# A change to a kernel

A Trainium2 kernel in Tile for eight cores. Each change is traced through the code before it is run; then its result is given, and at the end why.

## The reference

~~~python
import numpy as np
import jax
import jax.numpy as jnp
def _softmax(x, axis=-1):
    return jax.nn.softmax(x, axis=axis)
def _gelu(x):
    return jax.nn.gelu(x, approximate=True)
def _silu(x):
    return jax.nn.silu(x)
def _sigmoid(x):
    return jax.nn.sigmoid(x)
def _layernorm(x, axis=-1, eps=1e-05):
    m = jnp.mean(x, axis=axis, keepdims=True)
    v = jnp.var(x, axis=axis, keepdims=True)
    return (x - m) / jnp.sqrt(v + eps)
def _scatter_add(tgt, idx, src, axis=0):
    return tgt.at[idx].add(src)
def _segment_sum(src, seg, n):
    return jax.ops.segment_sum(src, seg, n)
kernel_name = 'mk_adj_preln_d2_adj_r2_f7a256'
def setup_float32(seed: int=0):
    np.random.seed(seed)
    _w = jnp.asarray
    def _rec_inputs():
        import jax
        import jax.numpy as jnp
        _gk = jax.random.key(0)
        x = 7.22e-05 + 1 * jax.random.normal(jax.random.fold_in(_gk, 1), (4096, 512), jnp.float32)
        _a = jax.random.bernoulli(jax.random.fold_in(_gk, 2), 0.00195312, (4096, 4096))
        _a = jnp.logical_or(_a, jnp.swapaxes(_a, -1, -2))
        _a = jnp.logical_or(_a, jnp.eye(4096, dtype=bool))
        _af = _a.astype(jnp.float32)
        adj = _af
        return (x, adj)
    x, adj = _rec_inputs()
    def _L0_gnn_setup():
        import jax, jax.numpy as jnp
        import numpy as np
        N = 4096
        D = 512
        key = jax.random.key(0)
        ks = jax.random.split(key, 13)
        w_scale = 1.0 / np.sqrt(D)
        inp = {'query': jax.random.normal(ks[0], (N, D), dtype=jnp.float32), 'key': jax.random.normal(ks[1], (N, D), dtype=jnp.float32), 'value': jax.random.normal(ks[2], (N, D), dtype=jnp.float32), 'adj_matrix': jax.random.randint(ks[3], (N, N), 0, 2).astype(jnp.float32), 'Wq': jax.random.normal(ks[4], (D, D), dtype=jnp.float32) * w_scale, 'bq': jax.random.normal(ks[5], (D,), dtype=jnp.float32) * 0.01, 'Wk': jax.random.normal(ks[6], (D, D), dtype=jnp.float32) * w_scale, 'bk': jax.random.normal(ks[7], (D,), dtype=jnp.float32) * 0.01, 'Wv': jax.random.normal(ks[8], (D, D), dtype=jnp.float32) * w_scale, 'bv': jax.random.normal(ks[9], (D,), dtype=jnp.float32) * 0.01, 'Wm': jax.random.normal(ks[10], (D, D), dtype=jnp.float32) * w_scale, 'bm': jax.random.normal(ks[11], (D,), dtype=jnp.float32) * 0.01}
        return inp
    _L0_gnn_all = _L0_gnn_setup()
    _L0_gnn_in = {k: v for k, v in _L0_gnn_all.items() if k in ('key', 'value', 'Wq', 'bq', 'Wk', 'bk', 'Wv', 'bv', 'Wm', 'bm')}
    del _L0_gnn_all
    def _L1_gnn_setup():
        import jax, jax.numpy as jnp
        import numpy as np
        N = 4096
        IN_FEATURES = 512
        OUT_FEATURES = 512
        key = jax.random.key(0)
        k_x, k_adj, k_w, k_b = jax.random.split(key, 4)
        x = jax.random.normal(k_x, (N, IN_FEATURES), dtype=jnp.float32)
        adj = jax.random.uniform(k_adj, (N, N), dtype=jnp.float32)
        stdv = 1.0 / np.sqrt(OUT_FEATURES)
        weight = jax.random.uniform(k_w, (IN_FEATURES, OUT_FEATURES), dtype=jnp.float32, minval=-stdv, maxval=stdv)
        bias = jax.random.uniform(k_b, (OUT_FEATURES,), dtype=jnp.float32, minval=-stdv, maxval=stdv)
        return {'x': x, 'adj': adj, 'weight': weight, 'bias': bias}
    _L1_gnn_all = _L1_gnn_setup()
    _L1_gnn_in = {k: v for k, v in _L1_gnn_all.items() if k in ('weight', 'bias')}
    del _L1_gnn_all
    return {'x': x, 'adj': adj, 'L0_gnn_key': _L0_gnn_in['key'], 'L0_gnn_value': _L0_gnn_in['value'], 'L0_gnn_Wq': _L0_gnn_in['Wq'], 'L0_gnn_bq': _L0_gnn_in['bq'], 'L0_gnn_Wk': _L0_gnn_in['Wk'], 'L0_gnn_bk': _L0_gnn_in['bk'], 'L0_gnn_Wv': _L0_gnn_in['Wv'], 'L0_gnn_bv': _L0_gnn_in['bv'], 'L0_gnn_Wm': _L0_gnn_in['Wm'], 'L0_gnn_bm': _L0_gnn_in['bm'], 'L1_gnn_weight': _L1_gnn_in['weight'], 'L1_gnn_bias': _L1_gnn_in['bias']}
def reference_float32(x, adj, L0_gnn_key, L0_gnn_value, L0_gnn_Wq, L0_gnn_bq, L0_gnn_Wk, L0_gnn_bk, L0_gnn_Wv, L0_gnn_bv, L0_gnn_Wm, L0_gnn_bm, L1_gnn_weight, L1_gnn_bias):
    import jax
    import jax.numpy as jnp
    def _L0_gnn_ref(query, key, value, adj_matrix, Wq, bq, Wk, bk, Wv, bv, Wm, bm):
        import jax, jax.numpy as jnp
        import numpy as np
        N = 4096
        D = 512
        q = query @ Wq.T + bq
        k = key @ Wk.T + bk
        v = value @ Wv.T + bv
        scale = q.shape[0] ** 0.5
        scores = jnp.einsum('nd,md->nm', q, k) / scale
        adj_scores = scores * adj_matrix
        adj_scores = jnp.where(jnp.abs(adj_scores) < 1e-05, -1000000000.0, adj_scores)
        prob = jax.nn.softmax(adj_scores, axis=-1)
        x = jnp.einsum('nm,md->nd', prob, v)
        return x @ Wm.T + bm
    def _L1_gnn_ref(x, adj, weight, bias):
        import jax, jax.numpy as jnp
        import numpy as np
        N = 4096
        IN_FEATURES = 512
        OUT_FEATURES = 512
        support = jnp.matmul(x, weight)
        output = jnp.matmul(adj, support)
        return output + bias
    h = jnp.maximum(_layernorm(x, axis=-1), 0.0)
    x = x + _L0_gnn_ref(h, L0_gnn_key, L0_gnn_value, adj, L0_gnn_Wq, L0_gnn_bq, L0_gnn_Wk, L0_gnn_bk, L0_gnn_Wv, L0_gnn_bv, L0_gnn_Wm, L0_gnn_bm)
    h = jnp.maximum(_layernorm(x, axis=-1), 0.0)
    x = x + _L1_gnn_ref(h, adj, L1_gnn_weight, L1_gnn_bias)
    return x
_drawn_inputs = setup_float32
def setup_float32(seed=0):
    import zlib
    import numpy as np
    out = dict(_drawn_inputs(seed))
    spreads = {}
    factors = {'L0_gnn_bq': 64.0,
     'L0_gnn_bk': 64.0,
     'L0_gnn_bv': 5.008,
     'L0_gnn_bm': 4.352,
     'L1_gnn_bias': 8.0}
    for name, (base, spread) in spreads.items():
        noise = np.random.default_rng([zlib.crc32(name.encode()), seed]).standard_normal(out[name].shape)
        drawn = base * np.exp(spread * noise) if base else spread * noise
        out[name] = jnp.asarray(drawn.astype(out[name].dtype))
    for name, factor in factors.items():
        out[name] = (out[name] * factor).astype(out[name].dtype)
    return out
def setup_inputs():
    return {k: jnp.asarray(v).astype(jnp.bfloat16) for k, v in setup_float32(0).items()}
def reference(**inputs):
    out = reference_float32(**{k: v.astype(jnp.float32) for k, v in inputs.items()})
    return jax.tree.map(lambda v: v.astype(jnp.bfloat16), out)
~~~

## The kernel

This version passes the check below. Lines that stand in the diff are not repeated here, as marked.

~~~python
from contextlib import ExitStack
import concourse.bass as bass
import concourse.tile as tile
from concourse import mybir
from concourse.masks import make_identity
# ... lines 6 to 21 stand in the diff
    out_d = outs[0]
    pid = nc.partition_id()
    def rows(ap):
        return ap.rearrange("(q r j) d -> q r j d", q=4, r=16, j=64)
    with (
        tc.tile_pool(name="const", bufs=1) as const,
        tc.tile_pool(name="big", bufs=1) as big,
        tc.psum_pool(name="psA", bufs=4) as psA,
        tc.psum_pool(name="psV", bufs=2) as psV,
        tc.psum_pool(name="psT", bufs=2) as psT,
# ... lines 32 to 53 stand in the diff
        def evac(out, in_):
            evac_n[0] += 1
            if evac_n[0] % 2:
# ... lines 57 to 161 stand in the diff
                    nc.tensor.transpose(
# ... lines 163 to 171 stand in the diff
                for k in range(4):
# ... lines 173 to 233 stand in the diff
                    av[:, bass.ds(pid * 2 + rr, 1), :, q * 1024 : q * 1024 + 1024].rearrange(
# ... lines 235 to 304 stand in the diff
            sl = work.tile([128, 512], BF, name="supl")
# ... lines 306 to 356 stand in the diff
~~~

## The check

Each version is built for the chip and then run in the instruction-level simulator with its race detector on. The run must end, and the outputs must be finite and agree with the reference within bounds. A version can fail by a data race, a semaphore race, a deadlock, NaN or inf, wrong values, a read of memory that it has not written, or a refusal by the build. The simulator fills memory that was never written with NaN and refuses most reads of bytes that still belong to an earlier tile. Tile gives a tile its slot at its first write; tiles of one tag take their slots in the order in which the code first writes them, while other ready work may be reordered; a deadlock over slots is found when the kernel is built.

## Change 1, to the kernel above

~~~diff
--- before.py
+++ after.py
@@ -6,16 +6,16 @@
 BF = mybir.dt.bfloat16
 F32 = mybir.dt.float32
 U32 = mybir.dt.uint32
+U16 = mybir.dt.uint16
 ALU = mybir.AluOpType
 ACT = mybir.ActivationFunctionType
 GROUPS = [list(range(8))]
 DOWN = 1e-9
 S0 = DOWN / 64.0
-EPS = 1.40625 * 2.0**-47
-assert EPS < 1e-5 * DOWN < EPS + 2.0**-54
+THR = 1e-5 * DOWN
 def input_shard_spec():
     cores = ("core_a", "core_b", "hbm")
-    return {"L0_gnn_key": (cores, None), "L0_gnn_Wk": (None, cores), "L0_gnn_Wm": (cores, None)}
+    return {"L0_gnn_Wm": (cores, None)}
 def kernel(tc, ins, outs):
     nc = tc.nc
     x_d, adj_d = ins["x"], ins["adj"]
@@ -32,22 +32,23 @@
         ExitStack() as ctx,
     ):
         ctx.enter_context(tc.manual_schedule(engines={mybir.EngineType.PE, mybir.EngineType.SP}))
-        keyT = big.tile([128, 8, 2048], BF, name="keyT", offset=0)
-        VW = [big.tile([128, 8, 512], BF, name=f"VW{s}", offset=32768 + s * 8192) for s in range(4)]
+        keyT = [big.tile([128, 8, 512], BF, name=f"keyT{q}", offset=q * 8192) for q in range(4)]
+        val = [big.tile([128, 8, 2, 512], BF, name=f"val{h}", offset=32768 + h * 16384) for h in range(2)]
+        warm = const.tile([128, 512], BF, name="lb")
+        nc.vector.memset(warm[:], 0.0)
         ident = const.tile([128, 128], BF, name="ident")
         make_identity(nc, ident[:])
         ones = const.tile([1, 128], BF, name="ones")
         nc.gpsimd.memset(ones[:], 1.0)
-        mhalf = const.tile([128, 1], F32, name="mhalf")
+        mhalf = const.tile([128, 4], F32, name="mhalf")
         nc.gpsimd.memset(mhalf[:], -0.5)
         qkT = const.tile([128, 4, 512], BF, name="qkT")
         xb = const.tile([128, 4, 512], BF, name="xb")
-        xf = const.tile([128, 4, 512], BF, name="xf")
-        lb = const.tile([128, 512], BF, name="lb")
         wl = const.tile([128, 4, 512], BF, name="wl")
+        W2g = const.tile([128, 8, 320], BF, name="W2g")
+        brow = const.tile([1, 1024], BF, name="brow")
         c_s = const.tile([128, 4], F32, name="c_s")
         bqk_s = const.tile([128, 4], F32, name="bqk_s")
-        u_b = const.tile([128, 4], BF, name="u_b")
         def mm(ps, lhsT, rhs, start, stop):
             nc.tensor.matmul(ps, lhsT, rhs, start=start, stop=stop)
         evac_n = [0]
@@ -57,105 +58,122 @@
                 nc.scalar.copy(out, in_)
             else:
                 nc.vector.tensor_copy(out, in_)
-        def layernorm_relu(pool, xin, h_out):
-            st = pool.tile([128, 6], F32, name="ln_st")
-            nc.vector.bn_stats(st[:], xin)
-            mv = pool.tile([128, 2], F32, name="ln_mv")
-            nc.vector.bn_aggr(mv[:], st[:])
-            ve = pool.tile([128, 1], F32, name="ln_ve")
-            nc.vector.tensor_scalar(ve[:], mv[:, 1:2], 1e-5, None, ALU.add)
-            rs = pool.tile([128, 1], F32, name="ln_rs")
-            nc.gpsimd.tensor_tensor(rs[:], ve[:], mhalf[:], ALU.pow)
-            nm = pool.tile([128, 1], F32, name="ln_nm")
-            nc.vector.scalar_tensor_tensor(nm[:], mv[:, 0:1], -1.0, rs[:], ALU.mult, ALU.mult)
-            nc.scalar.activation(h_out, xin, ACT.Relu, bias=nm[:], scale=rs[:])
+        def transposes(src):
+            ps = psT.tile([128, 512], BF, name="tp")
+            for a in range(4):
+                nc.tensor.transpose(ps[:, a * 128 : a * 128 + 128], src[:, a * 128 : a * 128 + 128], ident[:])
+            return ps
         work = ctx.enter_context(tc.tile_pool(name="work", bufs=2))
-        wqp = ctx.enter_context(tc.tile_pool(name="wqp", bufs=6))
         av = rows(adj_d)
         def load_adj(t):
             rr, par = divmod(t, 2)
-            a = work.tile([128, 4096], BF, name="adj")
+            a = work.tile([128, 4096], BF, name="adj", bufs=3)
+            if t == 1:
+                nc.gpsimd.tensor_copy(a[0:1, 0:2], kTl[3][0:1, 0:2])
             for q in range(4):
                 nc.sync.dma_start(
                     a[q * 32 : q * 32 + 32, :],
                     av[q, bass.ds(pid * 2 + rr, 1), :, :].rearrange("r (j u) m -> j u (r m)", u=2)[:, par, :],
                 )
             return a
-        with (
-            tc.tile_pool(name="head", bufs=1) as hp,
-            tc.tile_pool(name="hwork", bufs=2) as hw,
-        ):
-            Mg = hp.tile([128, 8, 320], BF, name="Mg")
-            W2g = hp.tile([128, 8, 320], BF, name="W2g")
-            with tc.collective(
-                replica_groups=GROUPS, shared_outs=[Mg[:], W2g[:], keyT[:]] + [v[:] for v in VW], sems=7
-            ) as cc:
-                kt = hp.tile([128, 4, 512], BF, name="kt")
-                nc.sync.dma_start(kt[:], ins["L0_gnn_key"].rearrange("(a p) d -> p a d", p=128))
+        def load_val(engine, h):
+            v = rows(ins["L0_gnn_value"])
+            for q in range(4):
+                engine.dma_start(
+                    val[h][q * 32 : q * 32 + 32, :, :, :].rearrange("p r u d -> p r (u d)"),
+                    v[q, 8 * h : 8 * h + 8, :, :].rearrange("r (j u) d -> j r (u d)", u=2),
+                )
+        with tc.tile_pool(name="head", bufs=1) as hp:
+            with tc.collective(replica_groups=GROUPS, shared_outs=[k[:] for k in keyT] + [W2g[:]], sems=5) as cc:
+                kt = hp.tile([128, 1, 4, 512], BF, name="kt")
+                nc.sync.dma_start(
+                    kt[:], ins["L0_gnn_key"].rearrange("(q i k) d -> k i q d", q=4, i=8)[:, bass.ds(pid, 1), :, :]
+                )
                 wq = hp.tile([128, 4, 512], BF, name="wq")
-                wk = hp.tile([128, 4, 64], BF, name="wk")
+                wk = hp.tile([128, 4, 512], BF, name="wk")
                 wv = hp.tile([128, 4, 512], BF, name="wv")
                 wm = hp.tile([64, 512], BF, name="wm")
-                nc.scalar.dma_start(wk[:], ins["L0_gnn_Wk"].rearrange("(p k) d -> p k d", p=128))
-                nc.scalar.dma_start(wq[:], ins["L0_gnn_Wq"].rearrange("(p k) d -> p k d", p=128))
+                for w_, n in ((wq, "L0_gnn_Wq"), (wk, "L0_gnn_Wk"), (wv, "L0_gnn_Wv")):
+                    nc.scalar.dma_start(w_[:], ins[n].rearrange("(p k) d -> p k d", p=128))
                 vecs = hp.tile([128, 3, 4], BF, name="vecs")
                 for n, b in enumerate(["L0_gnn_bq", "L0_gnn_bk", "L0_gnn_bv"]):
                     nc.gpsimd.dma_start(vecs[:, n, :], ins[b].rearrange("(p k) -> p k", p=128))
-                brow = hp.tile([1, 1024], BF, name="brow")
                 nc.gpsimd.dma_start(brow[:, 0:512], ins["L0_gnn_bm"].rearrange("(a p) -> a p", a=1))
                 nc.gpsimd.dma_start(brow[:, 512:1024], ins["L1_gnn_bias"].rearrange("(a p) -> a p", a=1))
-                xt = hp.tile([128, 2, 1024], BF, name="xt")
-                vt = hp.tile([128, 2, 1024], BF, name="vt")
-                for dst, src in ((xt, x_d), (vt, ins["L0_gnn_value"])):
-                    v = rows(src)
-                    for q in range(4):
-                        nc.sync.dma_start(
-                            dst[q * 32 : q * 32 + 32, :, :],
-                            v[q, bass.ds(pid * 2, 2), :, :].rearrange("r (j u) d -> j r (u d)", u=2),
+                xv = rows(x_d)
+                for q in range(4):
+                    nc.sync.dma_start(
+                        xb[q * 32 : q * 32 + 32, :, :].rearrange("p (r u) d -> p r (u d)", u=2),
+                        xv[q, bass.ds(pid * 2, 2), :, :].rearrange("r (j u) d -> j r (u d)", u=2),
+                    )
+                nc.sync.dma_start(wm[:], ins["L0_gnn_Wm"][:, :])
+                adjs = [load_adj(0)]
+                def bcast(sem, dst, src):
+                    inc = cc.remote_dma_broadcast_einops(dst, src, remote_sem=cc.sems[sem], repeat="R p f -> S p R f")
+                    cc.wait_inc(cc.sems[sem], inc, acquire=[dst])
+                ps = psA.tile([128, 512], F32, name="sc")
+                for k in range(8):
+                    mm(ps[:], warm[:, 0:128], warm[:], True, True)
+                kTl = []
+                for q in range(4):
+                    ps = transposes(kt[:, 0, q, :])
+                    k_ = hp.tile([128, 512], BF, name=f"kTl{q}")
+                    evac(k_[:], ps[:])
+                    bcast(q, keyT[q][:], k_[:])
+                    kTl.append(k_)
+                st = hp.tile([128, 4, 6], F32, name="st")
+                mv = hp.tile([128, 4, 2], F32, name="mv")
+                for t in range(4):
+                    nc.vector.bn_stats(st[:, t, :], xb[:, t, :])
+                for t in range(4):
+                    nc.vector.bn_aggr(mv[:, t, :], st[:, t, :])
+                ve = hp.tile([128, 4], F32, name="ve")
+                nc.vector.tensor_scalar(ve[:], mv[:, :, 1], 1e-5, None, ALU.add)
+                rs = hp.tile([128, 4], F32, name="rs")
+                nc.gpsimd.tensor_tensor(rs[:], ve[:], mhalf[:], ALU.pow)
+                nm = hp.tile([128, 4], F32, name="nm")
+                nc.vector.scalar_tensor_tensor(nm[:], mv[:, :, 0], -1.0, rs[:], ALU.mult, ALU.mult)
+                h = []
+                for t in range(4):
+                    h_ = hp.tile([128, 512], BF, name=f"h{t}")
+                    if t % 2:
+                        nc.scalar.activation(h_[:], xb[:, t, :], ACT.Relu, bias=nm[:, t : t + 1], scale=rs[:, t : t + 1])
+                    else:
+                        nc.vector.tensor_scalar(
+                            h_[:], xb[:, t, :], rs[:, t : t + 1], nm[:, t : t + 1], ALU.mult, ALU.add
                         )
-                    if dst is xt:
-                        nc.sync.dma_start(wm[:], ins["L0_gnn_Wm"][:, :])
-                        nc.sync.dma_start(wv[:], ins["L0_gnn_Wv"].rearrange("(p k) d -> p k d", p=128))
-                xtv = xt[:].rearrange("p r (u d) -> p (r u) d", u=2)
-                vtv = vt[:].rearrange("p r (u d) -> p (r u) d", u=2)
-                adjs = [load_adj(0), load_adj(1)]
-                def bcast(sem, dst, src):
-                    return cc.remote_dma_broadcast_einops(dst, src, remote_sem=cc.sems[sem], repeat="R p f -> S p R f")
-                kTl = hp.tile([128, 4, 512], BF, name="kTl")
-                kinc = 0
-                for db in range(4):
-                    ps = psT.tile([128, 512], BF, name="tp")
+                    h.append(h_)
+                M = hp.tile([128, 4, 512], BF, name="M")
+                for a in range(4):
+                    ps = psA.tile([128, 512], F32, name="sc")
+                    for k in range(4):
+                        mm(ps[:], wq[:, k, a * 128 : a * 128 + 128], wk[:, k, :], k == 0, k == 3)
+                    evac(M[:, a, :], ps[:])
+                u_b = hp.tile([128, 4], BF, name="u_b")
+                psu = psV.tile([128, 512], F32, name="pv")
+                for g, w_ in ((0, wk), (1, wq)):
                     for a in range(4):
-                        nc.tensor.transpose(ps[:, a * 128 : a * 128 + 128], kt[:, a, db * 128 : db * 128 + 128], ident[:])
-                    evac(kTl[:, db, :], ps[:])
-                kinc = bcast(0, keyT[:], kTl[:].rearrange("p a b -> p (a b)"))
-                ml = hp.tile([128, 320], BF, name="ml")
-                nc.gpsimd.memset(ml[:, 256:320], 0.0)
-                ps = psA.tile([128, 512], F32, name="sc")
-                for a in range(4):
-                    for k in range(4):
-                        mm(ps[:, a * 64 : a * 64 + 64], wq[:, k, a * 128 : a * 128 + 128], wk[:, k, :], k == 0, k == 3)
-                for k in range(4):
-                    mm(ps[0:1, 256:320], vecs[:, 0, k : k + 1], wk[:, k, :], k == 0, k == 3)
-                nc.vector.tensor_copy(ml[:, 0:256], ps[:, 0:256])
-                nc.vector.tensor_copy(ml[0:1, 256:320], ps[0:1, 256:320])
-                inc = bcast(1, Mg[:], ml[:])
-                cc.wait_inc(cc.sems[1], inc, acquire=[Mg[:]])
-                bB = hp.tile([128, 8, 128], BF, name="bB")
-                nc.vector.tensor_copy(bB[:, 0:4, :], vecs[:, 0, :].unsqueeze(2).to_broadcast([128, 4, 128]))
-                psu = psV.tile([128, 512], F32, name="pv")
-                for a in range(4):
-                    for k in range(4):
-                        mm(psu[:, a : a + 1], wq[:, k, a * 128 : a * 128 + 128], vecs[:, 1, k : k + 1], k == 0, k == 3)
-                nc.vector.tensor_copy(u_b[:], psu[:, 0:4])
+                        for k in range(4):
+                            mm(
+                                psu[:, g * 4 + a : g * 4 + a + 1],
+                                w_[:, k, a * 128 : a * 128 + 128],
+                                vecs[:, g, k : k + 1],
+                                k == 0,
+                                k == 3,
+                            )
+                nc.vector.tensor_scalar(bqk_s[:], psu[:, 0:4], S0, None, ALU.mult)
+                nc.vector.tensor_copy(u_b[:], psu[:, 4:8])
+                bB = hp.tile([128, 4, 128], BF, name="bB")
+                nc.vector.tensor_copy(bB[:], vecs[:, 0, :].unsqueeze(2).to_broadcast([128, 4, 128]))
                 hT = hp.tile([128, 4, 512], BF, name="hT")
                 for t in range(4):
-                    h = hw.tile([128, 512], BF, name="h")
-                    layernorm_relu(hw, xtv[:, t, :], h[:])
-                    ps = psT.tile([128, 512], BF, name="tp")
-                    for a in range(4):
-                        nc.tensor.transpose(ps[:, a * 128 : a * 128 + 128], h[:, a * 128 : a * 128 + 128], ident[:])
-                    evac(hT[:, :, t * 128 : t * 128 + 128], ps[:].rearrange("p (a n) -> p a n", a=4))
+                    ps = transposes(h[t][:])
+                    dst = hT[:, :, t * 128 : t * 128 + 128]
+                    src = ps[:].rearrange("p (a n) -> p a n", a=4)
+                    if t % 2:
+                        nc.scalar.activation(dst, src, ACT.Relu)
+                    else:
+                        nc.vector.tensor_scalar(dst, src, 0.0, None, ALU.max)
                 wmT = hp.tile([128, 4, 64], BF, name="wmT")
                 ps = psT.tile([128, 512], BF, name="tp")
                 for k in range(4):
@@ -163,9 +181,24 @@
                         ps[:, k * 64 : k * 64 + 64], wm[:].rearrange("o (p k) -> o p k", k=4)[:, :, k], ident[0:64, 0:64]
                     )
                 nc.vector.tensor_copy(wmT[:], ps[:, 0:256].rearrange("p (k o) -> p k o", k=4))
+                for kb in range(4):
+                    ps = psA.tile([128, 512], F32, name="sc")
+                    for a in range(4):
+                        mm(ps[:], M[:, a, kb * 128 : kb * 128 + 128], hT[:, a, :], a == 0, a == 3)
+                    if kb % 2:
+                        nc.vector.tensor_scalar(qkT[:, kb, :], ps[:], S0, bqk_s[:, kb : kb + 1], ALU.mult, ALU.add)
+                    else:
+                        nc.scalar.activation(qkT[:, kb, :], ps[:], ACT.Identity, bias=bqk_s[:, kb : kb + 1], scale=S0)
+                psc = psV.tile([128, 512], F32, name="pv")
+                for t in range(4):
+                    for a in range(4):
+                        mm(psc[:, t : t + 1], hT[:, a, t * 128 : t * 128 + 128], u_b[:, a : a + 1], a == 0, False)
+                    for k in range(4):
+                        mm(psc[:, t : t + 1], bB[:, k, :], vecs[:, 1, k : k + 1], False, k == 3)
+                nc.vector.tensor_scalar(c_s[:], psc[:, 0:4], S0, None, ALU.mult)
                 w2l = hp.tile([128, 320], BF, name="w2l")
                 nc.gpsimd.memset(w2l[:, 256:320], 0.0)
-                ps = psA.tile([128, 512], F32, name="sc")
+                ps = psV.tile([128, 512], F32, name="pv")
                 for a in range(4):
                     for k in range(4):
                         mm(ps[:, a * 64 : a * 64 + 64], wv[:, k, a * 128 : a * 128 + 128], wmT[:, k, :], k == 0, k == 3)
@@ -173,61 +206,19 @@
                     mm(ps[0:1, 256:320], vecs[:, 2, k : k + 1], wmT[:, k, :], k == 0, k == 3)
                 nc.vector.tensor_copy(w2l[:, 0:256], ps[:, 0:256])
                 nc.vector.tensor_copy(w2l[0:1, 256:320], ps[0:1, 256:320])
-                inc = bcast(2, W2g[:], w2l[:])
-                cc.wait_inc(cc.sems[2], inc, acquire=[W2g[:]])
-                M = hp.tile([128, 4, 512], BF, name="M")
-                nc.vector.tensor_copy(
-                    M[:].rearrange("p a (R c) -> p R a c", R=8), Mg[:, :, 0:256].rearrange("p R (a c) -> p R a c", a=4)
-                )
-                bqrow = hp.tile([1, 512], BF, name="bqrow")
-                nc.vector.tensor_copy(bqrow[:].rearrange("p (R c) -> p R c", R=8), Mg[0:1, :, 256:320])
-                psu = psV.tile([128, 512], F32, name="pv")
-                for kb in range(4):
-                    mm(psu[:, kb : kb + 1], bqrow[:, kb * 128 : kb * 128 + 128], ones[:, 0:1], True, True)
-                nc.vector.tensor_scalar(bqk_s[:], psu[:, 0:4], S0, None, ALU.mult)
-                for kb in range(4):
-                    ps = psA.tile([128, 512], F32, name="sc")
-                    for a in range(4):
-                        mm(ps[:], M[:, a, kb * 128 : kb * 128 + 128], hT[:, a, :], a == 0, a == 3)
-                    nc.scalar.activation(qkT[:, kb, :], ps[:], ACT.Identity, bias=bqk_s[:, kb : kb + 1], scale=S0)
-                psc = psV.tile([128, 512], F32, name="pv")
-                for t in range(4):
-                    for a in range(4):
-                        mm(psc[:, t : t + 1], hT[:, a, t * 128 : t * 128 + 128], u_b[:, a : a + 1], a == 0, False)
-                    for k in range(4):
-                        mm(psc[:, t : t + 1], bB[:, k, :], vecs[:, 1, k : k + 1], False, k == 3)
-                nc.vector.tensor_scalar(c_s[:], psc[:, 0:4], S0, None, ALU.mult)
-                vwl = hp.tile([128, 4, 512], BF, name="vwl")
-                for s in range(4):
-                    ps = psT.tile([128, 512], BF, name="tp")
-                    for a in range(4):
-                        nc.tensor.transpose(ps[:, a * 128 : a * 128 + 128], vtv[:, s, a * 128 : a * 128 + 128], ident[:])
-                    vTt = hw.tile([128, 512], BF, name="vTt")
-                    evac(vTt[:], ps[:])
-                    ps2 = psA.tile([128, 512], F32, name="sc")
-                    for a in range(4):
-                        mm(ps2[:], vTt[:, a * 128 : a * 128 + 128], W2g[:, :, a * 64 : a * 64 + 64], a == 0, a == 3)
-                    evac(vwl[:, s, :], ps2[:])
-                    bcast(3 + s, VW[s][:], vwl[:, s, :])
-                cc.wait_inc(cc.sems[0], kinc, acquire=[keyT[:]])
-                for s in range(4):
-                    cc.wait_inc(cc.sems[3 + s], kinc, acquire=[VW[s][:]])
-                ps = psV.tile([128, 512], F32, name="pv")
-                mm(ps[:], ones[:], W2g[0:1, :, 256:320], True, False)
-                mm(ps[:], ones[:], brow[:, 0:512], False, True)
-                for t in range(4):
-                    nc.vector.tensor_tensor(xb[:, t, :], ps[:], xtv[:, t, :], ALU.add)
-                ps = psV.tile([128, 512], F32, name="pv")
-                mm(ps[:], ones[:], brow[:, 512:1024], True, True)
-                nc.vector.tensor_copy(lb[:], ps[:])
-                nc.sync.dma_start(wl[:], ins["L1_gnn_weight"].rearrange("(k p) d -> p k d", p=128))
+                bcast(4, W2g[:], w2l[:])
+                adjs.append(load_adj(1))
+                nc.gpsimd.tensor_copy(val[0][0:1, 0, 0, 0:2], kTl[3][0:1, 0:2])
+                load_val(nc.gpsimd, 0)
+                adjs.append(load_adj(2))
         mid = ctx.enter_context(tc.tile_pool(name="mid", bufs=1, reuse_waits="tile"))
+        PTs = [mid.tile([128, 4, 1024], BF, name=f"PT{t}") for t in range(2)]
         SUP = [mid.tile([128, 8, 512], BF, name=f"sup{t}") for t in range(2)]
         adjT = [mid.tile([128, 16, 4, 64], BF, name=f"adjT{t}") for t in range(2)]
-        PTs = [mid.tile([128, 4, 1024], BF, name=f"PT{t}") for t in range(2)]
-        def transpose_adj(t, dst):
+        lb = warm
+        def load_adjq(t):
             rr, par = divmod(t, 2)
-            a = work.tile([128, 4, 1024], BF, name="adjq", bufs=1)
+            a = work.tile([128, 4, 1024], BF, name="adj", bufs=3)
             for q in range(4):
                 nc.sync.dma_start(
                     a[q * 32 : q * 32 + 32, :, :],
@@ -235,70 +226,106 @@
                         "b r (j u) m -> j u b (r m)", u=2
                     )[:, par],
                 )
+            return a
+        def transpose_adj(a, dst):
             d = dst[:].rearrange("p r b f -> p r (b f)").bitcast(U32).rearrange("p r (b n) -> p r b n", b=4)
             for bn in range(4):
                 nc.vector.transpose(d[:, :, bn, :], a[:, bn, :].bitcast(U32).rearrange("p (r j) -> p r j", r=16))
-        def scores(t, hook=None):
+        chains = []
+        def tick():
+            for c in list(chains):
+                c[0] -= 1
+                if c[0] == 0:
+                    try:
+                        c[0] = next(c[1])
+                    except StopIteration:
+                        chains.remove(c)
+        mx, w = {}, {}
+        def scores(t, q):
             a = adjs[t]
-            mx = work.tile([128, 4], F32, name="mx")
-            w = []
-            for q in range(4):
-                if hook and q == 3:
-                    hook()
-                t1 = work.tile([128, 1024], BF, name="t1")
-                for c2 in range(2):
-                    c = 2 * q + c2
-                    ps = psA.tile([128, 512], F32, name="sc")
-                    for kb in range(4):
-                        mm(ps[:], qkT[:, kb, t * 128 : t * 128 + 128], keyT[:, c, kb * 512 : kb * 512 + 512], kb == 0, kb == 3)
-                    nc.scalar.activation(t1[:, c2 * 512 : c2 * 512 + 512], ps[:], ACT.Identity, bias=c_s[:, t : t + 1])
-                wq_ = wqp.tile([128, 1024], BF, name="w")
-                nc.vector.tensor_tensor(wq_[:], t1[:], a[:, q * 1024 : q * 1024 + 1024], ALU.mult)
-                mk = work.tile([128, 1024], BF, name="mk", bufs=1)
-                nc.vector.tensor_scalar(mk[:], wq_[:], -EPS, EPS, ALU.max, ALU.min)
-                nc.vector.tensor_tensor(mk[:], mk[:], wq_[:], ALU.is_equal)
-                nc.vector.tensor_tensor_reduce(
-                    wq_[:], wq_[:], mk[:], 1.0 / DOWN, -3.0e38, ALU.subtract, ALU.max, mx[:, q : q + 1]
-                )
-                w.append(wq_)
+            if q == 0:
+                mx[t] = work.tile([128, 4], F32, name="mx")
+                w[t] = []
+            t1 = work.tile([128, 1024], BF, name="t1")
+            for c in range(2):
+                ps = psA.tile([128, 512], F32, name="sc")
+                for kb in range(4):
+                    mm(
+                        ps[:],
+                        qkT[:, kb, t * 128 : t * 128 + 128],
+                        keyT[q][:, 4 * c : 4 * c + 4, kb * 128 : kb * 128 + 128],
+                        kb == 0,
+                        kb == 3,
+                    )
+                nc.scalar.activation(t1[:, c * 512 : c * 512 + 512], ps[:], ACT.Identity, bias=c_s[:, t : t + 1])
+            w_ = work.tile([128, 1024], BF, name="w", bufs=6)
+            nc.vector.tensor_tensor(w_[:], t1[:], a[:, q * 1024 : q * 1024 + 1024], ALU.mult)
+            mk = work.tile([128, 1024], BF, name="mk")
+            if q % 2:
+                nc.scalar.activation(mk[:], w_[:], ACT.Abs)
+            else:
+                nc.vector.tensor_scalar(mk[:].bitcast(U16), w_[:].bitcast(U16), 0x7FFF, None, ALU.bitwise_and)
+            nc.vector.tensor_scalar(mk[:], mk[:], THR, None, ALU.is_lt)
+            nc.vector.tensor_tensor_reduce(
+                w_[:], w_[:], mk[:], 1.0 / DOWN, -3.0e38, ALU.subtract, ALU.max, mx[t][:, q : q + 1]
+            )
+            w[t].append(w_)
+        def softmax(t):
             nmx = work.tile([128, 1], F32, name="nmx")
-            nc.vector.tensor_reduce(nmx[:], mx[:], mybir.AxisListType.X, ALU.max, negate=True)
-            if t + 2 < 4:
-                adjs.append(load_adj(t + 2))
+            nc.vector.tensor_reduce(nmx[:], mx[t][:], mybir.AxisListType.X, ALU.max, negate=True)
             ds = work.tile([128, 4], F32, name="ds")
             PT = PTs[t % 2]
             for q in range(4):
-                nc.scalar.activation(w[q][:], w[q][:], ACT.Exp, bias=nmx[:], accum_out=ds[:, q : q + 1])
+                nc.scalar.activation(w[t][q][:], w[t][q][:], ACT.Exp, bias=nmx[:], accum_out=ds[:, q : q + 1])
                 tp = work.tile([128, 512], U32, name="tpq", bufs=3)
                 nc.vector.transpose(
-                    tp[:].rearrange("p (n r) -> p r n", r=16), w[q][:].bitcast(U32).rearrange("p (r j) -> p r j", r=16)
+                    tp[:].rearrange("p (n r) -> p r n", r=16), w[t][q][:].bitcast(U32).rearrange("p (r j) -> p r j", r=16)
                 )
                 for bn in range(4):
                     nc.sync.dma_start(PT[q * 32 : q * 32 + 32, bn, :].bitcast(U32), tp[bn * 32 : bn * 32 + 32, :])
             return PT, ds
-        def attend(t, PT, ds):
-            ps = psV.tile([128, 512], F32, name="pv")
+        pv_ps = {}
+        def attend(t, PT, k):
+            if k == 0:
+                pv_ps[t] = psV.tile([128, 512], F32, name="pv")
             P4 = PT[:].rearrange("p b (n r u) -> p (b n) r u", r=16, u=2)
-            for s in range(4):
-                rr, u = divmod(s, 2)
-                for R in range(8):
-                    mm(ps[:], P4[:, :, 2 * R + rr, u], VW[s][:, R, :], s == 0 and R == 0, s == 3 and R == 7)
+            for i in range(8 * k, 8 * k + 8):
+                r, u = divmod(i, 2)
+                mm(pv_ps[t][:], P4[:, :, r, u], val[r // 8][:, r % 8, u, :], i == 0, i == 31)
+        def chain(t, ds, cc, sem, dst):
             den = work.tile([128, 1], F32, name="den")
             nc.vector.tensor_reduce(den[:], ds[:], mybir.AxisListType.X, ALU.add)
             rden = work.tile([128, 1], F32, name="rden")
             nc.vector.reciprocal(rden[:], den[:])
-            x1 = work.tile([128, 512], F32, name="x1")
-            nc.vector.scalar_tensor_tensor(x1[:], ps[:], rden[:], xb[:, t, :], ALU.mult, ALU.add)
-            h2 = work.tile([128, 512], BF, name="h2")
-            layernorm_relu(work, x1[:], h2[:])
-            nc.gpsimd.tensor_tensor(xf[:, t, :], x1[:], lb[:], ALU.add)
-            return h2
-        def support(cc, sem, dst, h2):
-            pt = psT.tile([128, 512], BF, name="tp")
+            o = work.tile([128, 512], BF, name="o", bufs=1)
+            nc.scalar.activation(o[:], pv_ps[t][:], ACT.Copy, scale=rden[:])
+            yield 1
+            pt = transposes(o[:])
+            oT = work.tile([128, 512], BF, name="oT", bufs=1)
+            nc.scalar.copy(oT[:], pt[:])
+            yield 1
+            ps = psV.tile([128, 512], F32, name="pv")
             for a in range(4):
-                nc.tensor.transpose(pt[:, a * 128 : a * 128 + 128], h2[:, a * 128 : a * 128 + 128], ident[:])
-            h2T = work.tile([128, 512], BF, name="h2T")
+                mm(ps[:], oT[:, a * 128 : a * 128 + 128], W2g[:, :, a * 64 : a * 64 + 64], a == 0, a == 3)
+            x1 = work.tile([128, 512], F32, name="x1", bufs=1)
+            nc.vector.tensor_tensor(x1[:], ps[:], xb[:, t, :], ALU.add)
+            st = work.tile([128, 6], F32, name="ln_st")
+            nc.vector.bn_stats(st[:], x1[:])
+            mv = work.tile([128, 2], F32, name="ln_mv")
+            nc.vector.bn_aggr(mv[:], st[:])
+            ve = work.tile([128, 1], F32, name="ln_ve")
+            nc.vector.tensor_scalar(ve[:], mv[:, 1:2], 1e-5, None, ALU.add)
+            rs = work.tile([128, 1], F32, name="ln_rs")
+            nc.gpsimd.tensor_tensor(rs[:], ve[:], mhalf[:, 0:1], ALU.pow)
+            nm = work.tile([128, 1], F32, name="ln_nm")
+            nc.vector.scalar_tensor_tensor(nm[:], mv[:, 0:1], -1.0, rs[:], ALU.mult, ALU.mult)
+            h2 = work.tile([128, 512], BF, name="h2", bufs=1)
+            nc.scalar.activation(h2[:], x1[:], ACT.Relu, bias=nm[:], scale=rs[:])
+            yield 2
+            pt = transposes(h2[:])
+            h2T = work.tile([128, 512], BF, name="h2T", bufs=1)
             nc.scalar.copy(h2T[:], pt[:])
+            yield 1
             ps2 = psV.tile([128, 512], F32, name="pv")
             for a in range(4):
                 mm(ps2[:], h2T[:, a * 128 : a * 128 + 128], wl[:, a, :], a == 0, a == 3)
@@ -306,51 +333,94 @@
             nc.scalar.copy(sl[:], ps2[:])
             inc = cc.remote_dma_broadcast_einops(dst[:], sl[:], remote_sem=sem, repeat="R p f -> S p R f")
             cc.wait_inc(sem, inc, acquire=[dst[:]])
+            nc.gpsimd.tensor_tensor(xb[:, t, :], x1[:], lb[:], ALU.add)
+        def start_chain(*args):
+            c = chain(*args)
+            chains.append([next(c), c])
         def gather(t, n, first, last):
             rr, u = divmod(t, 2)
             v = adjT[n][:].rearrange("p r b (n u) -> p r (b n) u", u=2)
             for R in range(8):
                 mm(acc[n][:], v[:, 2 * R + rr, :, u], SUP[t][:, R, :], first and R == 0, last and R == 7)
         with tc.collective(replica_groups=GROUPS, shared_outs=[SUP[0][:], SUP[1][:]], sems=2) as cc:
-            s0 = scores(0)
-            s1 = scores(1)
-            transpose_adj(0, adjT[0])
-            h20 = attend(0, *s0)
-            s2 = scores(2, lambda: support(cc, cc.sems[0], SUP[0], h20))
-            transpose_adj(1, adjT[1])
-            h21 = attend(1, *s1)
-            s3 = scores(3, lambda: support(cc, cc.sems[1], SUP[1], h21))
+            for q in range(4):
+                scores(0, q)
+            s0 = softmax(0)
+            load_val(nc.sync, 1)
+            for q in range(4):
+                scores(1, q)
+                if q == 2:
+                    bb = work.tile([128, 512], BF, name="bb", bufs=1)
+                    ps = psV.tile([128, 512], F32, name="pv")
+                    mm(ps[:], ones[:], W2g[0:1, :, 256:320], True, False)
+                    mm(ps[:], ones[:], brow[:, 0:512], False, True)
+                    nc.scalar.copy(bb[:], ps[:])
+                    ps = psV.tile([128, 512], F32, name="pv")
+                    mm(ps[:], ones[:], brow[:, 512:1024], True, True)
+                    nc.scalar.copy(lb[:], ps[:])
+                    for t in range(4):
+                        nc.gpsimd.tensor_tensor(xb[:, t, :], xb[:, t, :], bb[:], ALU.add)
+            aq0 = load_adjq(0)
+            nc.sync.dma_start(wl[:], ins["L1_gnn_weight"].rearrange("(k p) d -> p k d", p=128))
+            s1 = softmax(1)
+            adjs.append(load_adj(3))
+            scores(2, 0)
+            scores(2, 1)
+            attend(0, s0[0], 0)
+            scores(2, 2)
+            attend(0, s0[0], 1)
+            scores(2, 3)
+            attend(0, s0[0], 2)
+            attend(0, s0[0], 3)
+            s2 = softmax(2)
+            aq1 = load_adjq(1)
+            transpose_adj(aq0, adjT[0])
+            start_chain(0, s0[1], cc, cc.sems[0], SUP[0])
+            for q in range(4):
+                scores(3, q)
+                tick()
+                attend(1, s1[0], q)
+                tick()
+            s3 = softmax(3)
+            transpose_adj(aq1, adjT[1])
+            start_chain(1, s1[1], cc, cc.sems[1], SUP[1])
+            for k in range(4):
+                attend(2, s2[0], k)
+                tick()
+            acc = [psA.tile([128, 512], F32, name="sc") for _ in range(4)]
+            gather(0, 0, True, False)
+            tick()
+            assert not chains
         for t in (2, 3):
             SUP.append(big.tile([128, 8, 512], BF, name=f"sup{t}", offset=(t - 2) * 8192))
             adjT.append(big.tile([128, 16, 4, 64], BF, name=f"adjT{t}", offset=t * 8192))
-        FIN = big.tile([128, 8, 2048], BF, name="FIN", offset=32768)
-        fl = work.tile([128, 4, 512], BF, name="fl", bufs=1)
+        for t in (2, 3):
+            transpose_adj(load_adjq(t), adjT[t])
+        FIN = [big.tile([128, 8, 512], BF, name=f"fin{n}", offset=32768 + n * 8192) for n in range(4)]
         with tc.collective(replica_groups=GROUPS, shared_outs=[SUP[2][:], SUP[3][:]], sems=2) as cc:
-            h22 = attend(2, *s2)
-            transpose_adj(2, adjT[2])
-            transpose_adj(3, adjT[3])
-            acc = [psA.tile([128, 512], F32, name="sc") for _ in range(4)]
+            start_chain(2, s2[1], cc, cc.sems[0], SUP[2])
+            for k in range(4):
+                attend(3, s3[0], k)
+                tick()
+            start_chain(3, s3[1], cc, cc.sems[1], SUP[3])
+            for t in range(2):
+                for n in range(4):
+                    if t or n:
+                        gather(t, n, t == 0, False)
+                        tick()
+            assert not chains
+        ov = rows(out_d)
+        with tc.collective(replica_groups=GROUPS, shared_outs=[f[:] for f in FIN], sems=4) as cc:
             for n in range(4):
-                if n == 3:
-                    support(cc, cc.sems[0], SUP[2], h22)
-                gather(0, n, True, False)
-            h23 = attend(3, *s3)
+                gather(2, n, False, False)
             for n in range(4):
-                if n == 3:
-                    support(cc, cc.sems[1], SUP[3], h23)
-                gather(1, n, False, False)
-        gather(2, 0, False, False)
-        gather(2, 1, False, False)
-        for n in range(4):
-            if n > 1:
-                gather(2, n, False, False)
-            gather(3, n, False, True)
-            nc.vector.tensor_tensor(fl[:, n, :], acc[n][:], xf[:, n, :], ALU.add)
-        with tc.collective(replica_groups=GROUPS, shared_outs=[FIN[:]], sems=1) as cc:
-            inc = cc.remote_dma_broadcast_einops(
-                FIN[:], fl[:].rearrange("p a b -> p (a b)"), remote_sem=cc.sems[0], repeat="R p f -> S p R f"
-            )
-            cc.wait_inc(cc.sems[0], inc, acquire=[FIN[:]])
-        ov = rows(out_d).rearrange("q r (j u) d -> q j r (u d)", u=2)
-        for q in range(4):
-            nc.sync.dma_start(ov[q], FIN[q * 32 : q * 32 + 32, :, :].rearrange("p R (r f) -> p (R r) f", r=2))
+                gather(3, n, False, True)
+                nc.vector.tensor_tensor(xb[:, n, :], acc[n][:], xb[:, n, :], ALU.add)
+                inc = cc.remote_dma_broadcast_einops(
+                    FIN[n][:], xb[:, n, :], remote_sem=cc.sems[n], repeat="R p f -> S p R f"
+                )
+                cc.wait_inc(cc.sems[n], inc, acquire=[FIN[n][:]])
+                rr, par = divmod(n, 2)
+                on = ov.rearrange("q (R r) (j u) d -> r u q j R d", r=2, u=2)[rr, par]
+                for q in range(4):
+                    nc.sync.dma_start(on[q], FIN[n][q * 32 : q * 32 + 32, :, :])
~~~

### Trace

**Step 1. Hunks in order.**
- Header: U16 added; `EPS` becomes `THR`; key and Wk are no longer sharded.
- Constants: `keyT` becomes four 8192-byte tiles and `VW` becomes two 16384-byte `val` tiles, same offsets. `warm`, `W2g` and `brow` are in const; `xf` goes.
- Head: new layernorm, local `M`, five broadcasts on sems 0 to 4; `adj` bufs=3.
- Mid: `PTs` first; `lb = warm`; `adjq` joins tag `adj`.
- Scores/softmax split; absolute-value mask; `attend` in quarters on raw value rows; `chain` generator with `tick`.
- Tail: reordered gathers, four `FIN` tiles and four sems.

**Step 2. Key layout.** `"(q i k) d -> k i q d"` at `i=pid` gives core R rows q*1024+R*128+k. `transposes` puts feature chunk a in columns a*128. `scores` reads `keyT[q][:, 4*c : 4*c + 4, kb*128...]`, 4×128=512 columns: for q=0, c=0 keys 0..511; for q=3, c=1 keys 3584..4095. These match `a[:, q*1024...]` and `t1[:, c*512...]`. The contraction chunk kb agrees with `qkT[:, kb]`.

**Step 3. Score algebra.** `M[:, a, :]` sums wq chunk a against wk over j=4p+k, so it is Wqᵀ·Wk. With g=0, wk meets `vecs[:, 0]`, giving Wkᵀbq in columns 0:4, read into `bqk_s`. With g=1, wq meets bk, columns 4:8 into `u_b`. `psc` adds h·u and bq·bk. Does one column's start wipe another in the shared bank? The Trainium skill's PSUM page says the first matmul's flag clears the bank's written bits, not its data; each column's group ends before the next starts, so finished columns keep their values.

**Step 4. Layernorm.** `xb` is loaded as t=2r+u, and `mv[:, :, 1]` is [128,4], matching `mhalf`. Even h tiles lack the relu at creation; is it lost? Both evacuations into `hT` apply it (`ACT.Relu` or `ALU.max` with 0.0). Closed for every t.

**Step 5. Mask.** Even q: U16 view, `bitwise_and` 0x7FFF, which clears the bf16 sign; the DVE operands page says raw-bit mode passes a uint16 stream and an immediate unconverted. Odd q: Abs on ScalarE. `is_lt THR` with THR=1e-14 gives 1.0 or 0.0. The removed assert placed EPS below 1e-5*DOWN and the next step of 2^-54 above it, so a bf16 magnitude at most EPS is exactly one below THR. The subtract with 1/DOWN gives −1e9 where masked, as the reference needs.

**Step 6. Value path.** `val[h]` at partition q*32+j, r, u holds row q*1024+(8h+r)*64+2j+u. `softmax` makes `P4[:, :, r, u]` for the same index. For i=0: r=0,u=0, `val[0]`; i=16: r=8, `val[1][:,0]`; i=31: r=15,u=1, stop. Then o = ps·rden, transposed, times `W2g[:, :, a*64:+64]` of 8×64=512 columns. The missing bias bv·Wmᵀ+bm enters `xb` through `bb` during `scores(1,2)`, before any chain reads it. `brow` is loaded in the head. `lb` is `warm`: zeros, then overwritten by `nc.scalar.copy(lb[:], ps[:])` before the first chain adds it; its early readers are the warm matmuls.

**Step 7. Chain ticks and `pv` (two banks).** Chain 0 starts at count 1, its read of `pv_ps[0]` already issued. In the scores(3) loop: q=0 first tick transposes o, `attend(1,0)` takes the second bank, second tick takes the freed first bank and yields 2; q=1 first tick 1, second tick transposes h2; q=2 first tick takes `ps2` and ends. Chain 1: ticks at k=0,1,(2 counts),3 and after `gather(0,0)`; empty, assert holds. Chain 2: transposes at k=0, `ps` at k=1, h2 at k=3, ends at gather(0,1). Chain 3 starts there, reaches `ps2` at gather(1,1). Never are more than two `pv` tiles needed before a release that precedes in PE order.

**Step 8. Tag `ds`, two slots.** `softmax(2)` first writes the third `ds` before `start_chain(0)` emits `den`, the last reader of the first `ds`. Is that a slot deadlock? `den` of chain 0 is a VectorE reduce needing only `ds` 0 and a fresh `den` slot. Manual scheduling covers only PE and SP (`engines={...PE, ...SP}`), so this ready reduce may go ahead of the blocked Exp. Likewise `ds` 3 waits for `den` of chain 1, which needs only finished softmax(1). No PE or SP instruction lies in either path, so the cycle does not form.

**Step 9. Other slots.** Tag `adj`, three slots: adj0, adj1, adj2, aq0 (after scores(0)), adj3 (after scores(1)), aq1, then two more after `transpose_adj(aq0)` and scores(3). SP order follows these, and none waits on a later SP item. Tag `w`, six slots: scores(3) needs softmax(2) tiles freed, whose transposes need `tpq` drained; PT0's readers, `attend(0, ..., 3)`, precede on PE. softmax(3) writes PT1 after `attend(1, ..., 3)`. `x1`, `o`, `oT`, `h2` and `h2T` have one slot, and chains use them in turn.

**Step 10. Overlays and space.** `val` (32768..65536) lies under `FIN`, but `attend(3)` ends in the collective before. `SUP[2..3]`, `adjT[2..3]` lie on `keyT`, last read by scores(3). How the collective readies remote bytes is not printed. Const about 21 KB, big 65536, work about 61 KB, mid 49152: near 197 KB, with over 10 KB spare below 208 KiB. The head's 36 KB is under mid's size.

**Step 11. Semaphores and early reads.** Each broadcast has its own sem: 0..4, then two, two, four, matching `sems=`. Each has a `wait_inc` with `acquire` of its destination directly after. `load_adj(1)` and `val[0]` are touched first from `kTl[3]`, filled by then, and the DMAs overwrite those bytes afterwards.

**Step 12. Output.** `gather` runs first=True only at t=0, once per bank, last at t=3. `xb[:, n]` holds x1+lb for its own tile n. `on[q]` is [32,8,512] as is `FIN[n][q*32...]`, row q*1024+(2R+rr)*64+2j+par. Correct. The bf16 add of `bb` adds one rounding, small against the output.

**Step 13. Operands.** `ACT.Copy` with `scale=rden[:]` reads PSUM on ScalarE; the ScalarE pages allow a per-partition scale. GpSimd touches only SBUF in `xb`, `bb`, `x1`, `lb`. Each VectorE add has one PSUM input.

**Step 14. Weighing.** No fault followed from the printed lines. The riskiest change is the third `ds` write ahead of its predecessor's last reader, closed by the manual schedule naming only PE and SP. Remaining doubt is in the builder's collective handling and the integer immediate. The forecast is a pass.

Verdict before the run: it passes the check (chance of passing: 77 in 100).

### Result

The version passed the check.

## Why change 1 passed

A near version gave wrong values:

~~~text
AssertionError: relative error 5.785170e-02 > 2e-2
assert 0.05785170255078206 < 0.02
~~~

From that version to this one:

~~~diff
--- before.py
+++ after.py
@@ -371,9 +371,9 @@
             attend(0, s0[0], 1)
             scores(2, 3)
+            attend(0, s0[0], 2)
+            attend(0, s0[0], 3)
             s2 = softmax(2)
             aq1 = load_adjq(1)
             transpose_adj(aq0, adjT[0])
-            attend(0, s0[0], 2)
-            attend(0, s0[0], 3)
             start_chain(0, s0[1], cc, cc.sems[0], SUP[0])
             for q in range(4):
~~~

The weakest place is the reuse of the two transposed-probability buffers. `PT = PTs[t % 2]` makes `softmax(2)` write the very tile that `s0[0]` names; it is not a fresh tile of a tag, so no slot is renewed and nothing keeps the old contents apart. Only code order says whose probabilities a read means: Tile derives its dependencies from the order of the accesses.

The passing version puts `attend(0, s0[0], 2)` and `attend(0, s0[0], 3)` before `s2 = softmax(2)`, so the overwrite waits for all 32 matmuls of row tile 0. The four `attend(1, s1[0], q)` likewise stand before `s3 = softmax(3)`.

The near version put those two calls after `softmax(2)`. Matmuls i = 16 to 31, which read `val[1]`, then waited for and used row tile 2's probabilities, while `den` still came from row tile 0's `ds`. Every access was ordered and every byte written, so the check reported only values: relative error 0.0579 against 0.02. The message names no line; the moved lines are the only difference between the versions. The rule comes from the code and from Tile's tracking of dependencies in code order.

On a chip. No chip run of this version is shown, and a pass in the simulator leaves that open.

The trace in hindsight. Step 9 holds the deciding fact, "PT0's readers, `attend(0, ..., 3)`, precede on PE", and adds that `softmax(3)` writes PT1 after `attend(1, ..., 3)`. It used that order for slots and did not ask whose values a later read would get; step 14 ranked the `ds` slot highest instead.

One slip: step 7's "Chain 3 starts there", at `gather(0, 1)`. `start_chain(3, ...)` stands before the gather loop; the tick after `gather(0, 1)` runs its second piece, the transposes of `o`. The finish at `gather(1, 1)` recounts correctly.

The pass settles the `ds` order of step 8 for this build. It also settles the doubts about collective handling and the integer immediate for the simulator only; the collective part rested on builder behaviour not printed.

To carry over. When a change splits a consumer of a fixed, alternating buffer into parts and interleaves them with later producers, check that every part stands before the producer that rewrites that buffer; dependency tracking orders a misplaced read after the overwrite and reports no race.
